# Merging the last two node-block rows of the tail into one interleaved step across SP, ACT, PE and DVE, with separate buffers for the final block

A Trainium2 kernel in raw Bass, reviewed for correctness before it was run.

## The reference

~~~python
import numpy as np
import jax
import jax.numpy as jnp
def _softmax(x, axis=-1):
    return jax.nn.softmax(x, axis=axis)
def _gelu(x):
    return jax.nn.gelu(x, approximate=True)
def _silu(x):
    return jax.nn.silu(x)
def _sigmoid(x):
    return jax.nn.sigmoid(x)
def _layernorm(x, axis=-1, eps=1e-05):
    m = jnp.mean(x, axis=axis, keepdims=True)
    v = jnp.var(x, axis=axis, keepdims=True)
    return (x - m) / jnp.sqrt(v + eps)
def _scatter_add(tgt, idx, src, axis=0):
    return tgt.at[idx].add(src)
def _segment_sum(src, seg, n):
    return jax.ops.segment_sum(src, seg, n)
kernel_name = 'mk_gnn_ffn_d1_gnn_r8_e6b54f'
def setup_inputs(seed: int=0):
    np.random.seed(seed)
    _w = jnp.asarray
    def _rec_inputs():
        import jax
        import jax.numpy as jnp
        _gk = jax.random.key(seed)
        x = -0.0006008 + 1.001 * jax.random.normal(jax.random.fold_in(_gk, 1), (6250, 256), jnp.float32)
        src = jax.random.randint(jax.random.fold_in(_gk, 2), (100000,), 0, 6250, jnp.int32)
        dst = jax.random.randint(jax.random.fold_in(_gk, 3), (100000,), 0, 6250, jnp.int32)
        _o = jnp.argsort(dst, stable=True)
        src = src[_o]
        dst = dst[_o]
        return (x, src, dst)
    x, src, dst = _rec_inputs()
    def _L0_gnn_setup():
        import jax, jax.numpy as jnp
        import numpy as np
        N_NODES = 1250
        N_EDGES = 40000
        D_IN = 256
        D_OUT = 256
        key = jax.random.key(seed)
        k1, k2, k3, k4 = jax.random.split(key, 4)
        x = jax.random.normal(k1, (N_NODES, D_IN), dtype=jnp.float32)
        edge_index = jax.random.randint(k2, (2, N_EDGES), 0, N_NODES, dtype=jnp.int64)
        weight = jax.random.normal(k3, (2 * D_IN, D_OUT), dtype=jnp.float32) / np.sqrt(2 * D_IN)
        bias = jax.random.normal(k4, (D_OUT,), dtype=jnp.float32)
        return {'x': x, 'edge_index': edge_index, 'weight': weight, 'bias': bias}
    _L0_gnn_all = _L0_gnn_setup()
    _L0_gnn_in = {k: v for k, v in _L0_gnn_all.items() if k in ('weight', 'bias')}
    del _L0_gnn_all
    def _L0_ffn_setup():
        import math
        import jax, jax.numpy as jnp
        import numpy as np
        CAPACITY_FACTOR = 1.25
        key = jax.random.key(seed)
        ks = jax.random.split(key, 5)
        B, L, D, F, E = (8, 1024, 256, 1024, 8)
        h = jax.random.normal(ks[0], (B, L, D), dtype=jnp.float32)
        gate_w = jax.random.normal(ks[1], (D, E), dtype=jnp.float32) * 0.02
        gate_b = jnp.zeros((E,), dtype=jnp.float32)
        w1 = jax.random.normal(ks[2], (E, D, F), dtype=jnp.float32) * (1.0 / math.sqrt(D))
        b1 = jnp.zeros((E, F), dtype=jnp.float32)
        w2 = jax.random.normal(ks[3], (E, F, D), dtype=jnp.float32) * (1.0 / math.sqrt(F))
        b2 = jnp.zeros((E, D), dtype=jnp.float32)
        return {'h': h, 'gate_w': gate_w, 'gate_b': gate_b, 'w1': w1, 'b1': b1, 'w2': w2, 'b2': b2}
    _L0_ffn_all = _L0_ffn_setup()
    _L0_ffn_in = {k: v for k, v in _L0_ffn_all.items() if k in ('gate_w', 'gate_b', 'w1', 'b1', 'w2', 'b2')}
    del _L0_ffn_all
    return {'x': x, 'src': src, 'dst': dst, 'L0_gnn_weight': _L0_gnn_in['weight'], 'L0_gnn_bias': _L0_gnn_in['bias'], 'L0_ffn_gate_w': _L0_ffn_in['gate_w'], 'L0_ffn_gate_b': _L0_ffn_in['gate_b'], 'L0_ffn_w1': _L0_ffn_in['w1'], 'L0_ffn_b1': _L0_ffn_in['b1'], 'L0_ffn_w2': _L0_ffn_in['w2'], 'L0_ffn_b2': _L0_ffn_in['b2']}
def reference(x, src, dst, L0_gnn_weight, L0_gnn_bias, L0_ffn_gate_w, L0_ffn_gate_b, L0_ffn_w1, L0_ffn_b1, L0_ffn_w2, L0_ffn_b2):
    import jax
    import jax.numpy as jnp
    def _L0_gnn_ref(x, edge_index, weight, bias):
        import jax, jax.numpy as jnp
        import numpy as np
        N_NODES = 1250
        N_EDGES = 40000
        D_IN = 256
        D_OUT = 256
        n = x.shape[0]
        src, dst = (edge_index[0], edge_index[1])
        summed = jax.ops.segment_sum(x[src], dst, num_segments=n)
        deg = jax.ops.segment_sum(jnp.ones_like(src, dtype=x.dtype), dst, num_segments=n)
        agg = summed / jnp.maximum(deg, 1.0)[:, None]
        out = jnp.concatenate([x, agg], axis=-1) @ weight
        out = out / jnp.linalg.norm(out, axis=-1, keepdims=True)
        return out + bias
    def _L0_ffn_ref(h, gate_w, gate_b, w1, b1, w2, b2):
        import math
        import jax, jax.numpy as jnp
        import numpy as np
        CAPACITY_FACTOR = 1.25
        B, L, D = h.shape
        E = gate_w.shape[1]
        T = B * L
        C = max(1, math.ceil(CAPACITY_FACTOR * T / E))
        x = h.reshape(T, D)
        logits = x @ gate_w + gate_b
        probs = jax.nn.softmax(logits, axis=-1)
        idx = jnp.argmax(probs, axis=-1)
        prb = jnp.take_along_axis(probs, idx[:, None], axis=1)[:, 0]
        one_hot = jax.nn.one_hot(idx, E, dtype=jnp.float32)
        pos = (jnp.cumsum(one_hot, axis=0) * one_hot).sum(-1).astype(jnp.int32) - 1
        kept = pos < C
        pos_safe = jnp.where(kept, pos, C)
        buf = jnp.zeros((E, C, D), dtype=h.dtype).at[idx, pos_safe].set(x, mode='drop')
        hmid = jax.nn.relu(jnp.einsum('ecd,edf->ecf', buf, w1) + b1[:, None, :])
        ybuf = jnp.einsum('ecf,efd->ecd', hmid, w2) + b2[:, None, :]
        pos_g = jnp.minimum(pos, C - 1)
        y_tok = ybuf[idx, pos_g] * (prb * kept)[:, None]
        y = y_tok.reshape(B, L, D)
        y = jnp.nan_to_num(y, nan=0.0, posinf=10000.0, neginf=-10000.0)
        return y
    edge_index = jnp.stack([src, dst])
    x = x + _L0_gnn_ref(_layernorm(x, axis=-1), edge_index, L0_gnn_weight, L0_gnn_bias)
    x = x + _L0_ffn_ref(_layernorm(x, axis=-1)[None], L0_ffn_gate_w, L0_ffn_gate_b, L0_ffn_w1, L0_ffn_b1, L0_ffn_w2, L0_ffn_b2)[0]
    return x
_drawn_inputs = setup_inputs
def setup_inputs(seed=0):
    import zlib
    import numpy as np
    out = dict(_drawn_inputs(seed))
    spreads = {'L0_ffn_gate_b': (0.0, 0.1), 'L0_ffn_b1': (0.0, 0.8), 'L0_ffn_b2': (0.0, 0.8)}
    factors = {}
    for name, (base, spread) in spreads.items():
        noise = np.random.default_rng([zlib.crc32(name.encode()), seed]).standard_normal(out[name].shape)
        drawn = base * np.exp(spread * noise) if base else spread * noise
        out[name] = jnp.asarray(drawn.astype(out[name].dtype))
    for name, factor in factors.items():
        out[name] = (out[name] * factor).astype(out[name].dtype)
    return out
~~~

## The kernel before

This version passed the check below.

Parts that the change does not touch are left out, as marked.

~~~python
import numpy as np
import concourse.bass as bass
from concourse import mybir
from contextlib import ExitStack
FP32 = mybir.dt.float32
BF16 = mybir.dt.bfloat16
I32 = mybir.dt.int32
I16 = mybir.dt.int16
ALU = mybir.AluOpType
ACT = mybir.ActivationFunctionType
AX = mybir.AxisListType.X
P = 128
N = 6250
D = 256
E_EDGES = 100000
NB = -(-N // P)
LAST = N - (NB - 1) * P
TQ = 4
QE = TQ * P
QH = 98
NQ = 2 * QH
QS = 4
FULLQ = E_EDGES // QE
TAIL = E_EDGES - FULLQ * QE
PAD_DST = 16383
GN = 32
GB = P // GN
XG = 7
XA = 6
LASTA = LAST // 16 * 16
ROWSA = (FULLQ - QH) // 16 * 16
NG = NB // XG
EX = 8
F = 1024
JF = F // P
KD = D // P
CAP = -(-5 * N // (4 * EX))
CH = -(-CAP // P)
SLOTS = CH * P
ROW = 260
C_OFF, C_RSTD, C_GATE, C_NODE = D, D + 1, D + 2, D + 3
EPS = 1e-5
AW = D + 1
GW = D + 2 * EX
TRIPS = NQ // QS
C0 = EX + 1
TABW = 2 * TRIPS + 6
PAIRS = (TRIPS - C0) // 2
LASTU = PAIRS + EX * CH
CODES = LASTU + 3
RV = EX + 1
CLEAR = 27 * AW
DISP_ROWS = EX * SLOTS + P
FAR = 1 << 20
KEPT = PAIRS
NRB = 7
REPLAYS = (7, 11, 15, KEPT - 1)
def gnn_moe_layer(nc, x, src, dst, gnn_w, gnn_b, gate_w, gate_b, w1, b1, w2, b2, out):
    ds = bass.ds
    xn_d = nc.dram_tensor("xn_d", (N, D), FP32, kind="Internal").ap()
    res_d = nc.dram_tensor("res_d", (KEPT * P, ROW), FP32, kind="Internal").ap()
    disp_d = nc.dram_tensor("disp_d", (DISP_ROWS, ROW), FP32, kind="Internal").ap()
    ctx = ExitStack()
    with ctx:
        def sb(name, shape, dt):
            return ctx.enter_context(nc.sbuf_tensor(name, shape, dt))
        def pb(name, shape):
            return ctx.enter_context(nc.psum_tensor(name, shape, FP32))
        def sem(name):
            return ctx.enter_context(nc.semaphore(name))
# ... lines 71 to 112 left out
        bn = sb("bn", [P, 6], FP32)
        xs = sb("xs", [P, ROW], FP32)
        ys = sb("ys", [P, ROW], FP32)
        b2_b = sb("b2_b", [P, D], FP32)
        hid = sb("hid", [P, F], FP32)
        hid_t = sb("hid_t", [P, JF, P], FP32)
        xc_t = hid_t[:, JF // 2:JF // 2 + KD, :]
        rbuf = ring[:, :, :].rearrange("p s c -> p (s c)")[:, 0:NRB * ROW].rearrange("p (s c) -> p s c", c=ROW)
        sent = sb("sent", [P, ROW], FP32)
        xl = sb("xl", [P, D], FP32)
        w1_flat = w1_sb[:, :, :].rearrange("p k f -> p (k f)")
        w2_flat = w2_sb[:, :, :].rearrange("p j f -> p (j f)")
        def carve(flat, at, n):
            return flat[:, at:at + n]
        XW = XG * D
        xin = [carve(w1_flat, g * XW, XW) for g in range(NG)]
        at = NG * XW
        bn1 = carve(w1_flat, at, XG * 6)
        mv1 = carve(w1_flat, at + 64, NG * XG * 2)
# ... lines 132 to 169 left out
        pool_turn = sem("pool_turn")
        sp_turn = sem("sp_turn")
        xin_in = [sem(f"xin_in{g}") for g in range(NG)]
        xin_rest = sem("xin_rest")
        var1_ready = sem("var1_ready")
        ln1_ready = sem("ln1_ready")
        rstd_ready = sem("rstd_ready")
        xn_dve = sem("xn_dve")
        acc_clear = sem("acc_clear")
        filler = sem("filler")
        xn_act = sem("xn_act")
        fill_out = sem("fill_out")
        tail_in = sem("tail_in")
        xn_out = sem("xn_out")
        stage_f = sem("stage_f")
        edges_t = sem("edges_t")
        edges_copied = sem("edges_copied")
        qblocks = sem("qblocks")
        qrow = sem("qrow")
# ... lines 189 to 246 left out
        def _(sp):
# ... lines 248 to 309 left out
            def load_node(t, known=None, rows=P):
                b = next_block(t, known)
                if not (isinstance(t, int) and t == 0):
                    sp.wait_ge(xb_free, t)
                sp.dma_start(xb[0:rows, :], x[ds(b, rows), :]).then_inc(xb_in, 16)
            def load_xs(u):
                sp.sem_inc(sp_turn, 1)
# ... lines 317 to 319 left out
            def keep_result(u):
                sp.wait_ge(res_ready, u + 1)
                sp.sem_inc(sp_turn, 1)
                sp.dma_start(res_d[ds(u * P, P), :], ys[:, :]).then_inc(res_kept, 16)
            def load_ys(u, kept=False):
                sp.load(code, ctab[0:1, ds(u, 1), :])
                first = sp.snap(code[0], min_val=0, max_val=EX * SLOTS)
# ... lines 327 to 336 left out
            def next_rows_in(t, u):
# ... lines 338 to 341 left out
                load_xs(u + 1)
            def trip(t, node=True, known=None, rows=P, next_known=None, next_rows=P, next_node=True, weights=False):
                if weights:
                    load_weights(t, 0)
                    load_weights(t, 1)
                if node:
# ... lines 348 to 350 left out
                    sp.wait_ge(x1_ready, t + 1)
                    sp.dma_start(out[ds(b, rows), :], row[0:rows, 0:D]).then_inc(x1_out, 16)
                    if next_node:
                        load_node(t + 1, next_known, next_rows)
# ... lines 355 to 372 left out
                load_ys(u, kept=True)
                trip(u * 2 + (C0 + 1))
            with sp.Fori(0, PAIRS - 1) as u:
                pair(u)
                sp.wait_ge(xc_ready, u + 1)
                sp.sem_inc(sp_turn, 1)
                next_rows_in(u * 2 + (C0 + 1), u)
            with sp.Fori(PAIRS - 1, PAIRS) as u:
                pair(u)
            sp.load([last], ends[0:1, 0:1])
            sp.reg_mov(t_reg, TRIPS)
            with sp.While(lambda: sp.snap(t_reg) + 1 < sp.snap(last)):
                trip(sp.snap(t_reg, min_val=TRIPS, max_val=TABW - 4))
                sp.reg_add(t_reg, t_reg, 1)
            trip(sp.snap(t_reg, min_val=TRIPS, max_val=TABW - 4), next_known=NB - 1, next_rows=LAST)
            sp.reg_add(t_reg, t_reg, 1)
            trip(sp.snap(t_reg, min_val=TRIPS, max_val=TABW - 3), known=NB - 1, rows=LAST, next_node=False)
            sp.reg_add(t_reg, t_reg, 2)
            sp.wait_ge(ends_ready, 1)
            sp.wait_ge(code_ready, PAIRS + 2)
            sp.wait_ge(xc_ready, PAIRS)
            sp.sem_inc(sp_turn, 1)
            sp.load([end], ends[0:1, 1:2])
            sp.reg_mov(u_reg, PAIRS)
# ... lines 397 to 399 left out
            with sp.While(lambda: sp.snap(u_reg) < sp.snap(end)):
                u = sp.snap(u_reg, min_val=PAIRS, max_val=LASTU)
                nxt, codes = sp.snap(u + 1), sp.snap(u + 3)
                sp.wait_ge(xc_ready, nxt)
                sp.sem_inc(sp_turn, 1)
                sp.wait_ge(code_ready, codes)
# ... lines 406 to 412 left out
        def _(pool):
# ... lines 414 to 428 left out
            pool.memset(g8[:, :, :], 0.0)
            pool.memset(ring[:, :, D:AW], 1.0).then_inc(pool_step, 1)
            pool.wait_ge(pool_step, 1)
            pool.affine_select(out=ident[:, :], in_=ident[:, :], compare_op=ALU.not_equal, fill=1.0,
# ... lines 433 to 582 left out
        def _(act):
# ... lines 584 to 595 left out
            rstd_start(0, 2)
            def edge_columns(m, to):
                for h, ps in enumerate((ps_a, ps_t)):
                    act.wait_ge(edges_t, 2 * m + h + 1)
                    act.activation(to[:, h * QH:(h + 1) * QH, :].rearrange("p q j -> p j q"),
                                   ps[:, 0:TQ, 0:QH], ACT.Copy).then_inc(edges_copied, 1)
            for g in range(NG):
                act.wait_ge(rstd_ready, g // 2 + 1)
                for b in range(XA):
                    c = g * XG + b
                    last = act.activation(xin[g][:, b * D:(b + 1) * D], xin[g][:, b * D:(b + 1) * D], ACT.Identity,
                                          scale=rstd1[:, c:c + 1], bias=off1[:, c:c + 1])
                last.then_inc(xn_act, 1)
                if g == 0:
                    edge_columns(0, src_t)
# ... lines 611 to 614 left out
                if g == 3:
                    edge_columns(1, dst_t)
                    act.wait_ge(edges_t, 5)
                    act.activation(b1_t[:, :], ps_a[:, 0, 0:EX * JF], ACT.Copy).then_inc(edges_copied, 1)
            def gather_rows(t, half):
                act.activation(idx[:, half * 2 * TQ:(half + 1) * 2 * TQ].rearrange("p (q j) -> p q j", j=TQ),
                               src_t[:, ds(t * QS + half * 2, 2), :], ACT.Copy).then_inc(idx_ready, 1)
            def extra_windows():
                v, v_end = (act.alloc_register(m) for m in ("window", "window_end"))
# ... lines 624 to 638 left out
            last, end, t_reg, u_reg = (act.alloc_register(n) for n in ("last_node_slot", "chunk_end", "slot", "chunk"))
            def prepare_node(t, known=None):
                if known is None:
                    act.load([blk], ntab[0:1, ds(t, 1)])
                    known = act.snap(blk, min_val=0, max_val=NB - 2)
                act.wait_ge(xb_in, 16 * (t + 1))
                act.wait_ge(deg_ready, t + 1)
                act.activation(cat[:, 0:D], xb[:, :], ACT.Identity, scale=rstd1[:, ds(known, 1)],
                               bias=off1[:, ds(known, 1)])
                act.activation(cat[:, D:2 * D], acc[:, ds(known * AW, D)], ACT.Identity, scale=sm[:, 21:22]
                               ).then_inc(cat_ready, 1)
            def late_row(t, node=True, next_node=True, next_known=None):
                if node:
                    act.wait_ge(cat_ps, t + 1)
                    act.activation(cat_t[:, :, :], ps_a[:, :, :], ACT.Copy).then_inc(catt_ready, 1)
                exponent(t)
                if node:
                    row_norm(t)
                    next_row(t)
                    if next_node:
                        prepare_node(t + 1, next_known)
            def chunk_columns(c):
                act.wait_ge(xc_ps, c)
                act.activation(cat_t[:, 0:KD, :], ps_a[:, 0:KD, :], ACT.Copy).then_inc(xct_ready, 1)
            def chunk(u):
                c = u + 1
                act.load(code, ctab[0:1, ds(u, 1), :])
                e = act.snap(code[1], min_val=0, max_val=EX - 1)
                hidden(c, 0)
                out_bias(c)
                hidden(c, 1, ps_q[0])
# ... lines 670 to 673 left out
            def chunk_rows(c):
                act.wait_ge(xs_in, 16 * c)
                act.activation(hid[:, 0:D], xs[:, 0:D], ACT.Identity, scale=xs[:, C_RSTD:C_RSTD + 1],
                               bias=xs[:, C_OFF:C_OFF + 1]).then_inc(xc_ready, 1)
            def out_bias(c):
                act.wait_ge(ys_in, 32 * c)
                act.activation(b2_b[:, :], b2_b[:, :], ACT.Identity, scale=ys[:, C_GATE:C_GATE + 1]
                               ).then_inc(bias_ready, 1)
            def exponent(t):
                act.wait_ge(logit_ready, t + 1)
                act.activation(g8[:, 1, :], g8[:, 0, :], ACT.Exp, scale=-1.0, bias=sm[:, 16:17],
                               accum_out=sm[:, 17:18])
                if not isinstance(t, int):
                    act.wait_ge(disp_out, 16 * t)
                act.activation(sent[:, :], row[:, :], ACT.Copy).then_inc(exp_ready, 1)
            def row_norm(t):
                act.wait_ge(z_ready, t + 1)
                act.activation(xl[:, :].rearrange("p (k d) -> p k d", k=KD), ps_a[:, 0:KD, :], ACT.Square,
                               accum_out=sm[:, 0:1])
                act.drain()
                rsqrt_start(sm[:, 2:3], sm[:, 0:1], sm[:, 1:2])
                act.drain()
                act.activation(sm[:, 3:4], sm[:, 0:1], ACT.Identity, scale=sm[:, 2:3])
                act.drain()
                act.activation(sm[:, 4:5], sm[:, 3:4], ACT.Identity, scale=sm[:, 2:3])
                act.drain()
                act.activation(sm[:, 5:6], sm[:, 4:5], ACT.Identity, scale=-0.5, bias=half3[:, :])
                act.drain()
                act.activation(sm[:, 6:7], sm[:, 5:6], ACT.Identity, scale=sm[:, 2:3]).then_inc(norm_ready, 1)
            def hidden(c, h, ps=ps_h):
                act.wait_ge(hid_ps, 2 * c - 1 + h)
                act.activation(hid[:, h * 512:(h + 1) * 512], ps[:, :], ACT.Copy).then_inc(hid_ready, 1)
            def relus(c, e, halves=range(2)):
                for h in halves:
# ... lines 708 to 711 left out
                    done.then_inc(hidt_ready, 1)
            def next_row(t):
                act.wait_ge(var2_ready, t + 1)
                rsqrt_start(sm[:, 12:13], sm[:, 9:10], sm[:, 11:12], eps_t[:, :]).then_inc(ln2_ready, 1)
            def trip(t, up=None, next_known=None):
                act.wait_ge(ring_free, t * QS * TQ + 2 * TQ)
                gather_rows(t, 1)
                if up is not None:
# ... lines 720 to 722 left out
                    e = act.snap(code[1], min_val=0, max_val=EX - 1)
                act.wait_ge(cat_ps, t + 1)
                act.activation(cat_t[:, :, :], ps_a[:, :, :], ACT.Copy).then_inc(catt_ready, 1)
                if up is not None:
                    act.wait_ge(xc_ps, c)
                    act.activation(xc_t, ps_t[:, 0:KD, :], ACT.Copy).then_inc(xct_ready, 1)
                    out_bias(c)
                exponent(t)
# ... lines 731 to 745 left out
            act.wait_ge(fill_out, 16 * CH)
            with act.Fori(0, PAIRS) as u:
                trip(u * 2 + C0, up=u)
                trip(u * 2 + (C0 + 1))
            act.load([last], ends[0:1, 0:1])
            act.reg_mov(t_reg, TRIPS)
            with act.While(lambda: act.snap(t_reg) + 1 < act.snap(last)):
                late_row(act.snap(t_reg, min_val=TRIPS, max_val=TABW - 4))
                act.reg_add(t_reg, t_reg, 1)
            late_row(act.snap(t_reg, min_val=TRIPS, max_val=TABW - 3), next_known=NB - 1)
            act.reg_add(t_reg, t_reg, 1)
            late_row(act.snap(t_reg, min_val=TRIPS, max_val=TABW - 2), next_node=False)
            act.reg_add(t_reg, t_reg, 1)
            late_row(act.snap(t_reg, min_val=TRIPS, max_val=TABW - 1), node=False)
            act.wait_ge(ends_ready, 1)
            act.load([end], ends[0:1, 1:2])
            act.reg_mov(u_reg, PAIRS)
            chunk_rows(PAIRS + 1)
            chunk_columns(PAIRS + 1)
            with act.While(lambda: act.snap(u_reg) < act.snap(end)):
                chunk(act.snap(u_reg, min_val=PAIRS, max_val=LASTU))
                act.reg_add(u_reg, u_reg, 1)
            out_bias(act.snap(u_reg) + 1)
        @block.tensor
        def _(pe):
# ... lines 771 to 775 left out
            def edge_transposes(m, staged):
                for h, ps in enumerate((ps_a, ps_t)):
# ... lines 778 to 780 left out
                    for j in range(TQ):
                        last = pe.transpose(ps[:, j, 0:QH], staged[0:QH, h * QE + j * P:h * QE + (j + 1) * P],
                                            ident[0:QH, 0:QH])
                    last.then_inc(edges_t, 1)
            edge_transposes(0, src_f)
            pe.wait_ge(const_in, 16 * 4)
# ... lines 787 to 789 left out
            for k in range(KD):
                last = pe.transpose(ps_q[1][:, k * P:(k + 1) * P], gb_sb[:, k * P:(k + 1) * P], ident[:, :])
            last.then_inc(gate_ps, 1)
            pe.wait_ge(qblocks, 1)
            for m in range(6):
                to = ps_b[0:1, m * QH:(m + 1) * QH] if m < 4 else ps_h[0:1, (m - 4) * QH:(m - 3) * QH]
                last = pe.matmul(to, qmf[0:QH, m:m + 1], ident[0:QH, 0:QH],
                                 start=True, stop=True)
            last.then_inc(qrow, 1)
            edge_transposes(1, dst_f)
            pe.wait_ge(b1_in, 16)
            pe.wait_ge(edges_copied, 3)
            pe.transpose(ps_a[:, 0, 0:EX * JF], b1_r, ident[0:EX * JF, 0:EX * JF]).then_inc(edges_t, 1)
            pe.wait_ge(gate_t, 1)
            for j, left in enumerate([[t[:, j * P:(j + 1) * P] for t in gw_t] for j in range(2 * KD)]
                                     + [[gb_t[:, k * P:(k + 1) * P] for k in range(KD)], [ones_f[:, :]] * KD]):
                for k in range(KD):
                    last = pe.matmul(ps_t[:, 4, j * EX:(j + 1) * EX], left[k], gw_sb[:, k, D + EX:GW],
                                     start=(k == 0), stop=(k == KD - 1), skip_group_check=True)
            last.then_inc(gate_ps, 1)
            pe.wait_ge(vrow, 1)
            pe.matmul(ps_b[:, 0:TABW], one_row[:, 0:P], tabs[3][:, 0:TABW], start=True, stop=True
# ... lines 812 to 834 left out
            def quad(t, k, between):
                ps = ps_q[k % 2]
                pe.wait_ge(sel_ready, t * QS + k + 1)
                for j in range(TQ):
                    pe.wait_ge(gathered[(k % 2) * TQ + j], 16 * (2 * t + k // 2 + 1))
                    mm = pe.matmul(ps[:, 0:AW], sel[:, k % 2, j, :], ring[:, (k % 2) * TQ + j, 0:AW],
                                   start=(j == 0), stop=(j == TQ - 1), skip_group_check=True)
                    mm.then_inc(ring_free, 1)
                    if j == TQ - 1:
                        pe.matmul(ps[:, AW + 1:AW + 2], ones[:, :], ones[:, 0:1], start=True, stop=True,
                                  skip_group_check=True).then_inc(visit_done, 1)
                    if j < len(between):
                        between[j]()
            def trip(t, u=None, quads=True, node=True, up_half=False, down_half=False, rows=P):
                c = None if u is None else u + 1
                def load_expert():
                    pe.load(code, ctab[0:1, ds(u, 1), :])
                def expert():
                    return pe.snap(code[1], min_val=0, max_val=EX - 1)
                def cat_transposes():
                    pe.wait_ge(cat_ready, t + 1)
                    for k in range(2 * KD):
                        last_ = pe.transpose(ps_a[:, k, :], cat[:, k * P:(k + 1) * P], ident[:, :])
                    last_.then_inc(cat_ps, 1)
                def xc_transposes(c=c, to=ps_t):
                    pe.wait_ge(xc_ready, c)
                    for k in range(KD):
                        last_ = pe.transpose(to[:, k, :], hid[:, k * P:(k + 1) * P], ident[:, :])
                    last_.then_inc(xc_ps, 1)
                def linear(h):
                    if h == 0:
                        pe.wait_ge(catt_ready, t + 1)
                    for k in (2 * h, 2 * h + 1):
                        last_ = pe.matmul(z_gate, cat_t[:, k, :], gw_sb[:, k, :],
                                          start=(k == 0), stop=(k == 2 * KD - 1))
                    if h == 1:
                        last_.then_inc(z_ready, 1)
                def up(h):
                    if h == 0:
                        pe.wait_ge(xct_ready, c)
                    elif quads:
                        pe.wait_ge(hid_ready, 2 * c - 1)
                    to = ps_q[0] if h and not quads else ps_h
                    for k in range(KD):
                        last_ = pe.matmul(to[:, :], (xc_t if quads else cat_t)[:, k, :],
                                          w1_sb[:, k, ds(expert() * F + h * 512, 512)],
                                          start=(k == 0), stop=(k == KD - 1))
                    last_.then_inc(hid_ps, 1)
                def hid_transposes(h):
                    pe.wait_ge(hid_ready, 2 * c - 1 + h)
                    for j in range(h * 4, h * 4 + 4):
                        last_ = pe.transpose(ps_t[:, j, :], hid[:, j * P:(j + 1) * P], ident[:, :])
                    last_.then_inc(hidt_ps, 1)
                def down(js):
                    for j in js:
                        if j == 0:
                            pe.wait_ge(y_read, c)
                        if j % 4 == 0:
                            pe.wait_ge(hidt_ready, 2 * c - 1 + j // 4)
                        last_ = pe.matmul(ps_y[:, 0:D], hid_t[:, j, :], w2_sb[:, j, ds(expert() * D, D)],
                                          start=(j == 0), stop=(j == JF - 1))
                    if js[-1] == JF - 1:
                        last_.then_inc(y_ready, 1)
                def counts():
                    pe.wait_ge(hot_ready, t + 1)
                    pe.matmul(ps_b[:, D:D + EX], tri[0:rows, :], hot[0:rows, :], start=True, stop=True)
                    pe.matmul(ps_b[:, D + EX:D + 2 * EX], ones[0:rows, :], hot[0:rows, :],
                              start=True, stop=True).then_inc(count_ps, 1)
                def steps(*parts_):
                    def run():
                        for on, f, *args in parts_:
                            if on:
                                f(*args)
# ... lines 908 to 918 left out
                         steps((up_half, hid_transposes, 0)),
                         steps((up_half, up, 1), (down_half, down, (4, 5, 6, 7)))],
                        [steps(),
                         steps((up_half, hid_transposes, 1)),
                         steps(),
                         steps()]]
                if quads:
                    for k in range(QS):
                        quad(t, k, plan[k])
                elif u is None:
                    steps((node, cat_transposes), (True, counts), (node, linear, 0), (node, linear, 1))()
                else:
                    steps((True, load_expert), (True, up, 0), (True, up, 1),
                          (True, hid_transposes, 0), (True, hid_transposes, 1), (True, down, range(JF // 2)),
                          (True, xc_transposes, c + 1, ps_a), (True, down, range(JF // 2, JF)))()
            with pe.Fori(0, C0) as t:
                trip(t)
            pe.wait_ge(weights_in, 16 * EX * (KD + JF // 4))
            with pe.Fori(0, PAIRS) as u:
                trip(u * 2 + C0, u, up_half=True)
                trip(u * 2 + (C0 + 1), u, down_half=True)
            pe.load([last], ends[0:1, 0:1])
            pe.reg_mov(t_reg, TRIPS)
            with pe.While(lambda: pe.snap(t_reg) < pe.snap(last) + 1):
                trip(pe.snap(t_reg, min_val=TRIPS, max_val=TABW - 2), quads=False)
                pe.reg_add(t_reg, t_reg, 1)
            trip(pe.snap(t_reg, min_val=TRIPS, max_val=TABW - 1), quads=False, node=False, rows=LAST)
            pe.wait_ge(ends_ready, 1)
            pe.load([end], ends[0:1, 1:2])
            pe.reg_mov(u_reg, PAIRS)
            pe.wait_ge(xc_ready, PAIRS + 1)
            for k in range(KD):
                columns = pe.transpose(ps_a[:, k, :], hid[:, k * P:(k + 1) * P], ident[:, :])
            columns.then_inc(xc_ps, 1)
            with pe.While(lambda: pe.snap(u_reg) < pe.snap(end)):
                trip(None, pe.snap(u_reg, min_val=PAIRS, max_val=LASTU), quads=False, node=False)
                pe.reg_add(u_reg, u_reg, 1)
        @block.vector
        def _(dve):
# ... lines 958 to 990 left out
            def gate_columns():
                dve.wait_ge(gate_ps, 1)
                dve.tensor_copy(gw_t[0], ps_y[:, :])
                dve.tensor_copy(gw_t[1], ps_q[0][:, :])
                dve.tensor_copy(gb_t, ps_q[1][:, 0:D]).then_inc(gate_t, 1)
            def gate_consts():
                dve.wait_ge(gate_ps, 2)
# ... lines 998 to 1167 left out
            def turn(t, k):
                s = (k + 1) % 2
                dve.drain()
                if k == 0:
                    dve.wait_ge(cat_ready, t + 1)
                dve.wait_ge(visit_done, t * QS + k + 1)
                add(s)
                selection(dve.snap(t * QS + k + 1, min_val=0, max_val=NQ), s).then_inc(sel_ready, 1)
                dve.load(pending[s], qtab[0:1, ds(t * QS + k + 1, 1), :])
            def block_of(t, known):
                if known is None:
                    dve.load([blk], ntab[0:1, ds(t, 1)])
                    return dve.snap(blk, min_val=0, max_val=NB - 2)
                return known
            def prepare_node(t, known=None):
                c = block_of(t, known)
                def s0():
                    dve.tensor_scalar(sm[:, 21:22], acc[:, ds(c * AW + D, 1)], 1.0, None, ALU.max)
                    dve.reciprocal(sm[:, 20:21], rstd1[:, ds(c, 1)])
                def s1():
                    dve.reciprocal(sm[:, 21:22], sm[:, 21:22]).then_inc(deg_ready, 1)
                return [s0, s1]
            def chains(*steps):
                steps = [list(c) for c in steps if c]
                for r in range(max([len(c) for c in steps], default=0)):
# ... lines 1193 to 1197 left out
            def nothing():
                pass
            def finish_row(t):
                def s0():
                    dve.wait_ge(count_ps, t + 1)
                    dve.tensor_tensor(g8[:, 6, :], ps_b[:, D:D + EX], seen[:, :], ALU.add)
                    dve.tensor_scalar(sm[:, 24:25], sm[:, 19:20], float(-SLOTS), float((EX + RV) * SLOTS - 1),
                                      ALU.mult, ALU.add)
                def s1():
                    dve.tensor_tensor(g8[:, 6, :], g8[:, 6, :], hot[:, :], ALU.mult)
                    dve.tensor_tensor(seen[:, :], ps_b[:, D + EX:D + 2 * EX], seen[:, :], ALU.add)
                def s2():
                    dve.tensor_reduce(sm[:, 22:23], g8[:, 6, :], AX, ALU.max)
                    dve.wait_ge(exp_ready, t + 1)
                    dve.reciprocal(sent[:, C_GATE:C_GATE + 1], sm[:, 17:18])
                def s3():
                    dve.tensor_scalar(sm[:, 23:24], sm[:, 22:23], float(CAP), float(EX * SLOTS), ALU.is_gt, ALU.mult)
                    dve.tensor_tensor(sm[:, 24:25], sm[:, 22:23], sm[:, 24:25], ALU.add)
                def s4():
                    dve.tensor_tensor(slot[:, :], sm[:, 23:24], sm[:, 24:25], ALU.add).then_inc(row_ready, 1)
                return [s0, s1, s2, s3, s4]
            def new_row(t, known):
                z = ps_a[:, :, :].rearrange("p k d -> p (k d)")
                def s0():
                    dve.wait_ge(norm_ready, t + 1)
                    dve.wait_ge(exp_ready, t + 1)
                    dve.wait_ge(x1_out, 16 * (t + 1))
                    dve.scalar_tensor_tensor(out=row[:, 0:D], in0=z[:, 0:D], scalar=sm[:, 6:7], in1=xb[:, :],
                                             op0=ALU.mult, op1=ALU.add).then_inc(xb_free, 1)
                    dve.tensor_copy(row[:, C_NODE:C_NODE + 1], node_id[:, ds(known, 1)])
                    dve.scalar_tensor_tensor(out=g8[:, 2, :], in0=z[:, D + EX:GW], scalar=sm[:, 20:21],
                                             in1=gate_c[:, 0:EX], op0=ALU.mult, op1=ALU.add)
                def s1():
                    dve.tensor_tensor(row[:, 0:D], row[:, 0:D], gb_sb[:, :], ALU.add).then_inc(x1_ready, 1)
                    dve.scalar_tensor_tensor(out=g8[:, 2, :], in0=z[:, D:D + EX], scalar=sm[:, 6:7],
                                             in1=g8[:, 2, :], op0=ALU.mult, op1=ALU.add)
                def s2():
# ... lines 1235 to 1241 left out
                return [s0, s1, s2, s3, s4]
            def normalise_row(t):
                def s0():
                    dve.wait_ge(ln2_ready, t + 1)
                    dve.scalar_tensor_tensor(out=sm[:, 13:14], in0=sm[:, 10:11], scalar=sm[:, 12:13],
                                             in1=sm[:, 12:13], op0=ALU.mult, op1=ALU.mult)
                    dve.tensor_scalar(sm[:, 14:15], sm[:, 8:9], sm[:, 12:13], -1.0, ALU.mult, ALU.mult)
                def s1():
                    dve.tensor_scalar(sm[:, 13:14], sm[:, 13:14], -0.5, 1.5, ALU.mult, ALU.add)
                    dve.scalar_tensor_tensor(out=g8[:, 2, :], in0=gate_c[:, EX:2 * EX], scalar=sm[:, 26:27],
# ... lines 1252 to 1255 left out
                return [s0, s1, s2]
            def route(t):
                def s0():
                    dve.scalar_tensor_tensor(out=g8[:, 0, :], in0=g8[:, 2, :], scalar=row[:, C_RSTD:C_RSTD + 1],
                                             in1=gateb_sb[:, :], op0=ALU.mult, op1=ALU.subtract)
                def s1():
                    dve.tensor_reduce(sm[:, 16:17], g8[:, 0, :], AX, ALU.min).then_inc(logit_ready, 1)
                def s2():
# ... lines 1264 to 1271 left out
                return [s0, s1, s2, s3, s4]
            def choose(u, whole=True):
                least = float(P) if whole else 1.0
                have, cand, hit, take, full = (g8[0:1, r, :] for r in (4, 5, 4, 7, 7))
                def s0():
                    dve.scalar_tensor_tensor(out=have, in0=seen[0:1, :], scalar=float(CAP), in1=taken[:, :],
                                             op0=ALU.min, op1=ALU.subtract)
                    if whole:
                        dve.tensor_scalar(full, seen[0:1, :], float(CAP), float(P - 1), ALU.is_ge, ALU.mult)
                def top_up():
                    dve.tensor_tensor(have, have, full, ALU.add)
                def s1():
                    dve.scalar_tensor_tensor(out=cand, in0=have, scalar=least, in1=rev[0:1, :],
                                             op0=ALU.is_ge, op1=ALU.mult)
# ... lines 1286 to 1305 left out
            def result(u, t=None):
                c = u + 1
                y, keep, lim = b2_b, cat[:, 0:D], cat[:, D:2 * D]
                def s0():
                    if t is not None:
                        dve.wait_ge(cat_ps, t + 1)
                    dve.wait_ge(y_ready, c)
                    dve.wait_ge(bias_ready, c)
# ... lines 1314 to 1329 left out
                return [s0, s2, s3, s4, s5, s6, s7]
            def trip(t, pick=None, take=None):
                known = dve.snap(blk, min_val=0, max_val=NB - 2)
                picks = [] if pick is None else choose(pick)
                turn(t, 0)
                chains(route(t), picks[:5])
                turn(t, 1)
                chains([] if take is None else result(take, t), picks[5:])
                turn(t, 2)
                chains(new_row(t, known), finish_row(t))
                turn(t, 3)
                dve.drain()
                chains(prepare_node(t + 1), normalise_row(t))
            def late_row(t, known=None, node=True, next_node=True, next_known=None):
                if known is None and node:
                    known = dve.snap(blk, min_val=0, max_val=NB - 2)
                dve.drain()
                chains(route(t))
                dve.drain()
                chains(finish_row(t))
                if node:
                    dve.drain()
                    chains(new_row(t, known))
                    dve.drain()
                    chains(normalise_row(t))
                    if next_node:
                        chains(prepare_node(t + 1, next_known))
            extra_windows()
            dve.wait_ge(const_in, 16 * 4)
            chains(prepare_node(0))
            dve.reg_mov(pending[1][0], 0)
            dve.reg_mov(pending[1][1], 0)
            dve.load(pending[0], qtab[0:1, 0:1, :])
            selection(0, 0).then_inc(sel_ready, 1)
            with dve.Fori(0, EX) as t:
                trip(t)
# ... lines 1366 to 1370 left out
            dve.drain()
            dve.wait_ge(visit_done, NQ + 1)
            add((NQ - 1) % 2)
            dve.drain()
            dve.load([last], ends[0:1, 0:1])
            dve.reg_mov(t_reg, TRIPS)
            with dve.While(lambda: dve.snap(t_reg) + 1 < dve.snap(last)):
                late_row(dve.snap(t_reg, min_val=TRIPS, max_val=TABW - 4))
                dve.reg_add(t_reg, t_reg, 1)
            late_row(dve.snap(t_reg, min_val=TRIPS, max_val=TABW - 4), next_known=NB - 1)
            dve.reg_add(t_reg, t_reg, 1)
            late_row(dve.snap(t_reg, min_val=TRIPS, max_val=TABW - 3), known=NB - 1, next_node=False)
            dve.reg_add(t_reg, t_reg, 1)
            late_row(dve.snap(t_reg, min_val=TRIPS, max_val=TABW - 2), node=False)
            dve.scalar_tensor_tensor(out=taken[:, :], in0=g8[0:1, 4, :], scalar=float(-P), in1=taken[:, :],
                                     op0=ALU.mult, op1=ALU.add)
            dve.drain()
            dve.tensor_scalar(g8[0:1, 4, :], seen[0:1, :], float(CAP), float(P - 1), ALU.min, ALU.add)
            dve.drain()
            dve.tensor_copy(left_i, g8[0:1, 4, :])
            dve.drain()
            dve.tensor_scalar(left_i, left_i, 7, None, ALU.logical_shift_right)
# ... lines 1393 to 1414 left out
_INS = ["x", "src", "dst", "L0_gnn_weight", "L0_gnn_bias", "L0_ffn_gate_w", "L0_ffn_gate_b",
        "L0_ffn_w1", "L0_ffn_b1", "L0_ffn_w2", "L0_ffn_b2"]
def kernel(**inputs):
# ... lines 1418 to 1421 left out
    for name in _INS:
        a = np.ascontiguousarray(inputs[name])
        arrays[f"in_{name}"] = a
        args.append(nc.dram_tensor(f"in_{name}", a.shape, mybir.dt.from_np(a.dtype), kind="ExternalInput").ap())
    args.append(nc.dram_tensor("out_0", (N, D), FP32, kind="ExternalOutput").ap())
# ... lines 1427 to 1430 left out
~~~

## The change

After the paired trips, the last full node block and the short final block (106 rows) used to run strictly one after the other through `xb` and `ps_a`. The change overlaps them. The final block's input is loaded early into the idle `xs` buffer (`x_last`), its features are prepared while the previous row is still being projected, its transposes go to `ps_h` and its projection to `ps_q[1]`. New `last_rows` routines on ACT and DVE and a `both` branch on PE replace two `late_row`/`trip` calls, and the semaphore numbering stays as it was.

~~~diff
--- before.py
+++ after.py
@@ -118,8 +118,9 @@
         hid_t = sb("hid_t", [P, JF, P], FP32)
         xc_t = hid_t[:, JF // 2:JF // 2 + KD, :]
         rbuf = ring[:, :, :].rearrange("p s c -> p (s c)")[:, 0:NRB * ROW].rearrange("p (s c) -> p s c", c=ROW)
         sent = sb("sent", [P, ROW], FP32)
+        x_last = xs[:, 0:D]
         xl = sb("xl", [P, D], FP32)
         w1_flat = w1_sb[:, :, :].rearrange("p k f -> p (k f)")
         w2_flat = w2_sb[:, :, :].rearrange("p j f -> p (j f)")
         def carve(flat, at, n):
@@ -175,8 +176,9 @@
         ln1_ready = sem("ln1_ready")
         rstd_ready = sem("rstd_ready")
         xn_dve = sem("xn_dve")
         acc_clear = sem("acc_clear")
+        last_in = sem("last_in")
         filler = sem("filler")
         xn_act = sem("xn_act")
         fill_out = sem("fill_out")
         tail_in = sem("tail_in")
@@ -378,14 +380,17 @@
                 sp.sem_inc(sp_turn, 1)
                 next_rows_in(u * 2 + (C0 + 1), u)
             with sp.Fori(PAIRS - 1, PAIRS) as u:
                 pair(u)
+            sp.wait_ge(xc_ready, PAIRS)
+            sp.sem_inc(sp_turn, 1)
+            sp.dma_start(xs[0:LAST, 0:D], x[(NB - 1) * P:(NB - 1) * P + LAST, :]).then_inc(last_in, 16)
             sp.load([last], ends[0:1, 0:1])
             sp.reg_mov(t_reg, TRIPS)
             with sp.While(lambda: sp.snap(t_reg) + 1 < sp.snap(last)):
                 trip(sp.snap(t_reg, min_val=TRIPS, max_val=TABW - 4))
                 sp.reg_add(t_reg, t_reg, 1)
-            trip(sp.snap(t_reg, min_val=TRIPS, max_val=TABW - 4), next_known=NB - 1, next_rows=LAST)
+            trip(sp.snap(t_reg, min_val=TRIPS, max_val=TABW - 4), next_node=False)
             sp.reg_add(t_reg, t_reg, 1)
             trip(sp.snap(t_reg, min_val=TRIPS, max_val=TABW - 3), known=NB - 1, rows=LAST, next_node=False)
             sp.reg_add(t_reg, t_reg, 2)
             sp.wait_ge(ends_ready, 1)
@@ -656,8 +661,25 @@
                     row_norm(t)
                     next_row(t)
                     if next_node:
                         prepare_node(t + 1, next_known)
+            def last_rows(t):
+                act.wait_ge(cat_ps, t + 1)
+                act.activation(cat_t[:, :, :], ps_a[:, :, :], ACT.Copy).then_inc(catt_ready, 1)
+                exponent(t)
+                act.wait_ge(last_in, 16)
+                act.wait_ge(deg_ready, t + 2)
+                act.activation(cat[:, 0:D], x_last, ACT.Identity, scale=rstd1[:, NB - 1:NB], bias=off1[:, NB - 1:NB])
+                act.activation(cat[:, D:2 * D], acc[:, (NB - 1) * AW:(NB - 1) * AW + D], ACT.Identity,
+                               scale=sm[:, 21:22]).then_inc(cat_ready, 1)
+                row_norm(t)
+                act.wait_ge(cat_ps, t + 2)
+                act.activation(cat_t[:, :, :].rearrange("p k d -> p (k d)"), ps_h[:, :], ACT.Copy
+                               ).then_inc(catt_ready, 1)
+                next_row(t)
+                exponent(t + 1)
+                row_norm(t + 1, ps_q[1][:, 0:D])
+                next_row(t + 1)
             def chunk_columns(c):
                 act.wait_ge(xc_ps, c)
                 act.activation(cat_t[:, 0:KD, :], ps_a[:, 0:KD, :], ACT.Copy).then_inc(xct_ready, 1)
             def chunk(u):
@@ -685,12 +707,11 @@
                                accum_out=sm[:, 17:18])
                 if not isinstance(t, int):
                     act.wait_ge(disp_out, 16 * t)
                 act.activation(sent[:, :], row[:, :], ACT.Copy).then_inc(exp_ready, 1)
-            def row_norm(t):
+            def row_norm(t, z=ps_a[:, 0:KD, :].rearrange("p k d -> p (k d)")):
                 act.wait_ge(z_ready, t + 1)
-                act.activation(xl[:, :].rearrange("p (k d) -> p k d", k=KD), ps_a[:, 0:KD, :], ACT.Square,
-                               accum_out=sm[:, 0:1])
+                act.activation(xl[:, :], z, ACT.Square, accum_out=sm[:, 0:1])
                 act.drain()
                 rsqrt_start(sm[:, 2:3], sm[:, 0:1], sm[:, 1:2])
                 act.drain()
                 act.activation(sm[:, 3:4], sm[:, 0:1], ACT.Identity, scale=sm[:, 2:3])
@@ -751,12 +772,10 @@
             act.reg_mov(t_reg, TRIPS)
             with act.While(lambda: act.snap(t_reg) + 1 < act.snap(last)):
                 late_row(act.snap(t_reg, min_val=TRIPS, max_val=TABW - 4))
                 act.reg_add(t_reg, t_reg, 1)
-            late_row(act.snap(t_reg, min_val=TRIPS, max_val=TABW - 3), next_known=NB - 1)
-            act.reg_add(t_reg, t_reg, 1)
-            late_row(act.snap(t_reg, min_val=TRIPS, max_val=TABW - 2), next_node=False)
-            act.reg_add(t_reg, t_reg, 1)
+            last_rows(act.snap(t_reg, min_val=TRIPS, max_val=TABW - 3))
+            act.reg_add(t_reg, t_reg, 2)
             late_row(act.snap(t_reg, min_val=TRIPS, max_val=TABW - 1), node=False)
             act.wait_ge(ends_ready, 1)
             act.load([end], ends[0:1, 1:2])
             act.reg_mov(u_reg, PAIRS)
@@ -844,29 +863,29 @@
                         pe.matmul(ps[:, AW + 1:AW + 2], ones[:, :], ones[:, 0:1], start=True, stop=True,
                                   skip_group_check=True).then_inc(visit_done, 1)
                     if j < len(between):
                         between[j]()
-            def trip(t, u=None, quads=True, node=True, up_half=False, down_half=False, rows=P):
+            def trip(t, u=None, quads=True, node=True, up_half=False, down_half=False, rows=P, both=False):
                 c = None if u is None else u + 1
                 def load_expert():
                     pe.load(code, ctab[0:1, ds(u, 1), :])
                 def expert():
                     return pe.snap(code[1], min_val=0, max_val=EX - 1)
-                def cat_transposes():
+                def cat_transposes(t=t, to=ps_a[:, :, :].rearrange("p k d -> p (k d)")):
                     pe.wait_ge(cat_ready, t + 1)
                     for k in range(2 * KD):
-                        last_ = pe.transpose(ps_a[:, k, :], cat[:, k * P:(k + 1) * P], ident[:, :])
+                        last_ = pe.transpose(to[:, k * P:(k + 1) * P], cat[:, k * P:(k + 1) * P], ident[:, :])
                     last_.then_inc(cat_ps, 1)
                 def xc_transposes(c=c, to=ps_t):
                     pe.wait_ge(xc_ready, c)
                     for k in range(KD):
                         last_ = pe.transpose(to[:, k, :], hid[:, k * P:(k + 1) * P], ident[:, :])
                     last_.then_inc(xc_ps, 1)
-                def linear(h):
+                def linear(h, t=t, to=z_gate):
                     if h == 0:
                         pe.wait_ge(catt_ready, t + 1)
                     for k in (2 * h, 2 * h + 1):
-                        last_ = pe.matmul(z_gate, cat_t[:, k, :], gw_sb[:, k, :],
+                        last_ = pe.matmul(to, cat_t[:, k, :], gw_sb[:, k, :],
                                           start=(k == 0), stop=(k == 2 * KD - 1))
                     if h == 1:
                         last_.then_inc(z_ready, 1)
                 def up(h):
@@ -894,9 +913,9 @@
                         last_ = pe.matmul(ps_y[:, 0:D], hid_t[:, j, :], w2_sb[:, j, ds(expert() * D, D)],
                                           start=(j == 0), stop=(j == JF - 1))
                     if js[-1] == JF - 1:
                         last_.then_inc(y_ready, 1)
-                def counts():
+                def counts(t=t):
                     pe.wait_ge(hot_ready, t + 1)
                     pe.matmul(ps_b[:, D:D + EX], tri[0:rows, :], hot[0:rows, :], start=True, stop=True)
                     pe.matmul(ps_b[:, D + EX:D + 2 * EX], ones[0:rows, :], hot[0:rows, :],
                               start=True, stop=True).then_inc(count_ps, 1)
@@ -924,8 +943,12 @@
                          steps()]]
                 if quads:
                     for k in range(QS):
                         quad(t, k, plan[k])
+                elif both:
+                    steps((True, cat_transposes), (True, linear, 0), (True, counts), (True, linear, 1),
+                          (True, cat_transposes, t + 1, ps_h), (True, linear, 0, t + 1, ps_q[1][:, 0:GW]),
+                          (True, linear, 1, t + 1, ps_q[1][:, 0:GW]), (True, counts, t + 1))()
                 elif u is None:
                     steps((node, cat_transposes), (True, counts), (node, linear, 0), (node, linear, 1))()
                 else:
                     steps((True, load_expert), (True, up, 0), (True, up, 1),
@@ -938,11 +961,13 @@
                 trip(u * 2 + C0, u, up_half=True)
                 trip(u * 2 + (C0 + 1), u, down_half=True)
             pe.load([last], ends[0:1, 0:1])
             pe.reg_mov(t_reg, TRIPS)
-            with pe.While(lambda: pe.snap(t_reg) < pe.snap(last) + 1):
-                trip(pe.snap(t_reg, min_val=TRIPS, max_val=TABW - 2), quads=False)
+            with pe.While(lambda: pe.snap(t_reg) + 1 < pe.snap(last)):
+                trip(pe.snap(t_reg, min_val=TRIPS, max_val=TABW - 4), quads=False)
                 pe.reg_add(t_reg, t_reg, 1)
+            trip(pe.snap(t_reg, min_val=TRIPS, max_val=TABW - 3), quads=False, both=True)
+            pe.reg_add(t_reg, t_reg, 2)
             trip(pe.snap(t_reg, min_val=TRIPS, max_val=TABW - 1), quads=False, node=False, rows=LAST)
             pe.wait_ge(ends_ready, 1)
             pe.load([end], ends[0:1, 1:2])
             pe.reg_mov(u_reg, PAIRS)
@@ -1215,15 +1240,14 @@
                     dve.tensor_tensor(sm[:, 24:25], sm[:, 22:23], sm[:, 24:25], ALU.add)
                 def s4():
                     dve.tensor_tensor(slot[:, :], sm[:, 23:24], sm[:, 24:25], ALU.add).then_inc(row_ready, 1)
                 return [s0, s1, s2, s3, s4]
-            def new_row(t, known):
-                z = ps_a[:, :, :].rearrange("p k d -> p (k d)")
+            def new_row(t, known, z=ps_a[:, :, :].rearrange("p k d -> p (k d)"), x_in=xb):
                 def s0():
                     dve.wait_ge(norm_ready, t + 1)
                     dve.wait_ge(exp_ready, t + 1)
                     dve.wait_ge(x1_out, 16 * (t + 1))
-                    dve.scalar_tensor_tensor(out=row[:, 0:D], in0=z[:, 0:D], scalar=sm[:, 6:7], in1=xb[:, :],
+                    dve.scalar_tensor_tensor(out=row[:, 0:D], in0=z[:, 0:D], scalar=sm[:, 6:7], in1=x_in[:, :],
                                              op0=ALU.mult, op1=ALU.add).then_inc(xb_free, 1)
                     dve.tensor_copy(row[:, C_NODE:C_NODE + 1], node_id[:, ds(known, 1)])
                     dve.scalar_tensor_tensor(out=g8[:, 2, :], in0=z[:, D + EX:GW], scalar=sm[:, 20:21],
                                              in1=gate_c[:, 0:EX], op0=ALU.mult, op1=ALU.add)
@@ -1339,9 +1363,9 @@
                 chains(new_row(t, known), finish_row(t))
                 turn(t, 3)
                 dve.drain()
                 chains(prepare_node(t + 1), normalise_row(t))
-            def late_row(t, known=None, node=True, next_node=True, next_known=None):
+            def late_row(t, known=None, node=True, next_known=None):
                 if known is None and node:
                     known = dve.snap(blk, min_val=0, max_val=NB - 2)
                 dve.drain()
                 chains(route(t))
@@ -1351,10 +1375,36 @@
                     dve.drain()
                     chains(new_row(t, known))
                     dve.drain()
                     chains(normalise_row(t))
-                    if next_node:
-                        chains(prepare_node(t + 1, next_known))
+                    chains(prepare_node(t + 1, next_known))
+            def last_degree(t):
+                def s0():
+                    dve.wait_ge(cat_ready, t + 1)
+                    dve.tensor_scalar(sm[:, 21:22], acc[:, (NB - 1) * AW + D:NB * AW], 1.0, None, ALU.max)
+                def s1():
+                    dve.reciprocal(sm[:, 21:22], sm[:, 21:22]).then_inc(deg_ready, 1)
+                return [s0, s1]
+            def last_deviation():
+                dve.reciprocal(sm[:, 20:21], rstd1[:, NB - 1:NB])
+            def last_rows(t):
+                known = dve.snap(blk, min_val=0, max_val=NB - 2)
+                dve.drain()
+                chains(last_degree(t), route(t))
+                dve.drain()
+                chains(finish_row(t))
+                dve.drain()
+                chains(new_row(t, known))
+                dve.drain()
+                chains(normalise_row(t), [last_deviation])
+                dve.drain()
+                chains(route(t + 1))
+                dve.drain()
+                chains(finish_row(t + 1))
+                dve.drain()
+                chains(new_row(t + 1, NB - 1, ps_q[1], x_last))
+                dve.drain()
+                chains(normalise_row(t + 1))
             extra_windows()
             dve.wait_ge(const_in, 16 * 4)
             chains(prepare_node(0))
             dve.reg_mov(pending[1][0], 0)
@@ -1376,12 +1426,10 @@
             dve.reg_mov(t_reg, TRIPS)
             with dve.While(lambda: dve.snap(t_reg) + 1 < dve.snap(last)):
                 late_row(dve.snap(t_reg, min_val=TRIPS, max_val=TABW - 4))
                 dve.reg_add(t_reg, t_reg, 1)
-            late_row(dve.snap(t_reg, min_val=TRIPS, max_val=TABW - 4), next_known=NB - 1)
-            dve.reg_add(t_reg, t_reg, 1)
-            late_row(dve.snap(t_reg, min_val=TRIPS, max_val=TABW - 3), known=NB - 1, next_node=False)
-            dve.reg_add(t_reg, t_reg, 1)
+            last_rows(dve.snap(t_reg, min_val=TRIPS, max_val=TABW - 4))
+            dve.reg_add(t_reg, t_reg, 2)
             late_row(dve.snap(t_reg, min_val=TRIPS, max_val=TABW - 2), node=False)
             dve.scalar_tensor_tensor(out=taken[:, :], in0=g8[0:1, 4, :], scalar=float(-P), in1=taken[:, :],
                                      op0=ALU.mult, op1=ALU.add)
             dve.drain()
~~~

## The check

The check is the build for the chip, then a run in the instruction-level simulator with its race detector on. The run must end, and the outputs must be finite and agree with the reference within bounds. The ways it can end:

A. it passes
B. a data race: two accesses to the same memory (SBUF, PSUM or DRAM) that nothing orders, a PSUM bank conflict among them
C. a semaphore race: a wait that different increments can meet, or an increment or clear that is not ordered with a wait and can change what the wait sees
D. deadlock or hang: instructions wait on each other for ever, whether the build finds the cycle, the simulator stops, or the run times out
E. NaN or inf turns up in an output or on the way
F. wrong values: finite, but they differ from the reference by more than the check allows
G. a read of memory that was never written or still holds another tile's data, or an access out of bounds
H. the build refuses the kernel: no space, an operand or instruction that the hardware rules do not allow, or a check of the builder such as low-precision accumulation
I. the chip stops the program with an error

## The review, before the run

Let T = `last` - 1. Constants: NB = 49, LAST = 106, TRIPS = 49, PAIRS = 20, GW = 272.

**`xs` used as `x_last` (least trusted).** The previous reader is ACT `chunk_rows(c)`, which increments `xc_ready`. SP issues only `load_xs(0..PAIRS-1)` before the tail, and the new DMA sits behind `sp.wait_ge(xc_ready, PAIRS)`, so chunk 20 has been read.
- ACT reads `x_last` after `act.wait_ge(last_in, 16)`. `last_in` has one producer and one DMA.
- DVE reads it in `new_row(t + 1, NB - 1, ps_q[1], x_last)` after `norm_ready` T+2, which follows ACT's wait through `cat_ready`, `catt_ready` and `z_ready`.
- The tail refill of `xs` follows SP's `trip(known=NB - 1)`. That trip waits `x1_ready` T+2, incremented in `new_row` s1, after s0 read `x_last`.
- Rows 106..127 keep chunk 20's data. They were written, and ACT waited for that load, so they are not unwritten memory. Around pair 19 about 45 blocks are routed against 19 chunks taken, so a whole chunk of real rows is expected. `counts` in the last trip still uses `rows=LAST`. An all-zero stale row could give a zero norm, but only in padding; this is unlikely.

**`sp_turn`.** It gets one extra increment. No visible code waits on it. The existing pattern places it after a wait, and the new code repeats that.

**`cat` and `cat_t`.** ACT rewrites `cat` only after `cat_ps` T+1, when PE has transposed row T. `cat_t` is rewritten after `cat_ps` T+2, which PE raises behind both linear halves of T.

**`sm[:, 20:22]`.** `last_degree` waits `cat_ready` T+1, so ACT has finished with the old `sm[:, 21:22]`. The old `sm[:, 20:21]` is still needed by `new_row(T)`, so `last_deviation` runs after it and a drain. `trip` already ran `prepare_node` beside `normalise_row`, so `normalise_row` does not need the old value. The visible finish, route and row steps leave column 21 alone.

**PSUM banks.**
- `ps_h`: last read by ACT `hidden`, and PE waited on that `hid_ready` in `hid_transposes(1)`. In the tail, `up(0)` reuses it after PE has seen `catt_ready` T+2.
- `ps_q[1]`: last read by DVE's final `add`. That precedes `deg_ready` T+2, then ACT's `cat_ready` T+2, then PE. 272 columns fit a bank.
- `ps_a` for row T is read by ACT, then by DVE after `norm_ready`. PE does not touch it again until the tail's chunk transposes.
- `ps_b`: `counts(t + 1)` waits `hot_ready` T+2, which follows `finish_row(T)`.
- The group open in `ps_a` while `counts` writes `ps_b` is in another bank.

**Counts.** PE formerly ran node trips up to t = `last`. It now loops to `last` - 2, handles T and T+1 in `both`, and adds 2 before the `node=False` trip at `last` + 1. ACT, DVE and SP agree. T and T+1 give two increments each of `cat_ready`, `cat_ps`, `catt_ready`, `z_ready`, `deg_ready`, `hot_ready`, `count_ps`, `exp_ready` and `norm_ready`. SP drops one `xb` load and ACT drops the matching `xb_in` wait. The extra `xb_free` increment has no later waiter.

**Deadlock walk.**
- ACT: the copy for T needs `cat_ps` T+1. `exponent(T)` needs `logit_ready`. The `cat` rewrite needs `deg_ready` T+2, and DVE gives that in the same rounds as `route(T)`.
- PE `counts(T)` needs only `hot_ready` T+1, so `z_ready` and `norm_ready` follow.
- DVE `normalise_row(T)` needs `ln2_ready`. ACT reaches it after `cat_ps` T+2, which needs only `cat_ready` T+2, already given.
- `exponent(T+1)` waits `disp_out` 16(T+1), from the dispatch that `finish_row(T)` triggers. `new_row(T+1)` waits for SP's output of row T. No cycle was found.

**`row`, `sent`, `sm[:, 6:7]`, `sm[:, 12:13]`, `sm[:, 16:17]`.** The same `exp_ready`, `x1_out`, `logit_ready` and `var2_ready` waits protect both rows. `exponent(T+1)` starts only after DVE has used row T's norm.

**Shapes and build.** `ps_a` and `cat_t` flatten to 512 columns and match `ps_h[:, :]`. `row_norm` now takes 256 flat columns in and out. The defaults `t=t` and `to=z_gate` bind when `trip` runs. `acc[:, (NB - 1) * AW + D:NB * AW]` is one column. The DMA of rows 6144..6249 is in bounds.

**Numerics.** The matmul order and the norm formula are unchanged.

Chances: A 86%, B 4%, C 1%, D 3%, E 1%, F 2%, G 1%, H 2%, I 0%.

Forecast: A

## The result

The version produced NaN or inf.

~~~text
NonfiniteError: dt.float32@sm_set:[[32, 128], [1, 1]]_acted has 22 nonfinite elements, 17.1875%
~~~

## The repair

A later version passed the same check. Against the failing version:

~~~diff
--- before.py
+++ after.py
@@ -378,18 +378,19 @@
                 pair(u)
                 sp.wait_ge(xc_ready, u + 1)
                 sp.sem_inc(sp_turn, 1)
                 next_rows_in(u * 2 + (C0 + 1), u)
             with sp.Fori(PAIRS - 1, PAIRS) as u:
                 pair(u)
             sp.wait_ge(xc_ready, PAIRS)
             sp.sem_inc(sp_turn, 1)
             sp.dma_start(xs[0:LAST, 0:D], x[(NB - 1) * P:(NB - 1) * P + LAST, :]).then_inc(last_in, 16)
+            sp.dma_start(xs[LAST:P, 0:D], x[0:P - LAST, :]).then_inc(last_in, 16)
             sp.load([last], ends[0:1, 0:1])
             sp.reg_mov(t_reg, TRIPS)
             with sp.While(lambda: sp.snap(t_reg) + 1 < sp.snap(last)):
                 trip(sp.snap(t_reg, min_val=TRIPS, max_val=TABW - 4))
                 sp.reg_add(t_reg, t_reg, 1)
             trip(sp.snap(t_reg, min_val=TRIPS, max_val=TABW - 4), next_node=False)
             sp.reg_add(t_reg, t_reg, 1)
             trip(sp.snap(t_reg, min_val=TRIPS, max_val=TABW - 3), known=NB - 1, rows=LAST, next_node=False)
             sp.reg_add(t_reg, t_reg, 2)
@@ -660,19 +661,19 @@
                 if node:
                     row_norm(t)
                     next_row(t)
                     if next_node:
                         prepare_node(t + 1, next_known)
             def last_rows(t):
                 act.wait_ge(cat_ps, t + 1)
                 act.activation(cat_t[:, :, :], ps_a[:, :, :], ACT.Copy).then_inc(catt_ready, 1)
                 exponent(t)
-                act.wait_ge(last_in, 16)
+                act.wait_ge(last_in, 32)
                 act.wait_ge(deg_ready, t + 2)
                 act.activation(cat[:, 0:D], x_last, ACT.Identity, scale=rstd1[:, NB - 1:NB], bias=off1[:, NB - 1:NB])
                 act.activation(cat[:, D:2 * D], acc[:, (NB - 1) * AW:(NB - 1) * AW + D], ACT.Identity,
                                scale=sm[:, 21:22]).then_inc(cat_ready, 1)
                 row_norm(t)
                 act.wait_ge(cat_ps, t + 2)
                 act.activation(cat_t[:, :, :].rearrange("p k d -> p (k d)"), ps_h[:, :], ACT.Copy
                                ).then_inc(catt_ready, 1)
                 next_row(t)
~~~

## Which parts matter

Each of these was run through the same check:

- only the part of the repair at lines 387 to 387 (from `sp.load([last], ends[0:1, 0:1])`) of the failing version: failed with a semaphore race ("SemaphoreRace: Activation (I-1983) waits for semaphore $121 last_in >= 16, which can be met by SP (I-465) (incremented it to 16) and also by SP (I-466) (incremented it to 32): on hardware the wait may pass after either.")
- only the part of the repair at lines 669 to 669 (from `act.wait_ge(last_in, 16)`) of the failing version: deadlocked ("DeadlockException: Deadlock detected! / simulate(): machine quiescent with 33 timeline(s) still parked — deadlock: /   core 0 I-1267: parked on SemWait { wait: SyncWait { sync_type: semaphore, id: 173, ant_name: Some("row_ready"), wait_mode: sem_ge_reg, wait_value: None, wait_reg: Some("Pool_tmp_1264") }, receive_overhead_ns: 8 }")

## Why

The fault is the partial load of the final block into `xs`, followed by a full-height read.

SP loads `xs[0:LAST, 0:D]` with LAST = 106. ACT then reads `x_last`, which is `xs[:, 0:D]`, on all 128 partitions. Partitions 106..127 therefore still hold what the last chunk load put there. That is 128 - 106 = 22 rows, and the message counts 22 nonfinite elements of 128 (17.1875%) in one column of `sm`.

Before the change the final block was loaded the same way, with `xb[0:rows, :]` and rows = LAST. The 22 padding rows of `xb` then held the preceding node block, which is ordinary nonzero input. `xs` holds dispatched chunk rows, which carry no such guarantee.

The constants show how this can happen. CAP is 977, CH is 8 and SLOTS is 1024. Seven chunks hold 896 tokens, so an expert filled to capacity has 81 tokens in its eighth chunk, and rows 81..127 of that chunk are never dispatched.

`choose`, as far as it is shown, lets such a chunk be taken during the pairs. `full` adds P - 1 once `seen` reaches CAP, so 81 + 127 = 208 passes the test against P. All 22 rows can therefore be undispatched filler.

The likely chain is as follows.
- The message names `sm` and an activation result, not `cat`, so the values read from `xs` were probably finite.
- `row_norm` passes no epsilon to `rsqrt_start(sm[:, 2:3], sm[:, 0:1], sm[:, 1:2])`, unlike `next_row`, which passes `eps_t`.
- If a padding row of `x_last` is zero, its offset is zero and no edges reach it, then its projection is zero. Its sum of squares is zero and the inverse root is not finite.
- Row T has 128 real rows, so exactly 22 nonfinite elements point to the padding of the final block, whose sum of squares `row_norm(t + 1, ps_q[1][:, 0:D])` takes.

Three things are not settled: the content of the filler, which chunk the last pair took, and the column of `sm`. The filler code and `rsqrt_start` are left out, and the message prints no offset.

The repair adds `sp.dma_start(xs[LAST:P, 0:D], x[0:P - LAST, :])`, which fills the 22 rows with real input rows. It also raises ACT's wait to `act.wait_ge(last_in, 32)`. The DMA is the cure. It restores what `xb` gave by its history: nonzero, finite padding. It does not merely hide the report. Results for those rows are still not wanted, since SP stores only the first `rows` = LAST rows to `out`.

The wait is the necessary partner, as the runs of parts show.
- With the DMA alone, `last_in` has two DMAs of 16 behind a wait for 16. The tool reports a semaphore race, because either DMA can meet the wait.
- With the wait alone, `last_in` never passes 16, and the run deadlocks. ACT stands at its `last_in` wait in `last_rows`, before `row_norm(t)`. DVE's `new_row(t)` waits for `norm_ready`, which that `row_norm` would raise. The next `row_ready` comes from `finish_row(t + 1)`, later in DVE's code. The one line printed is Pool parked on `row_ready`, which fits.

The `ps_h` and `ps_q[1]` placement, the PE loop bounds and the `sm` column ordering are unchanged by the repair and have nothing to do with the fault.

## On a chip

The same rows would be stale on a chip, so, if the chain above is right, a nonfinite norm is likely there too in partitions 106..127. By the VectorE skill page each partition is an independent lane and only 106 rows are stored, so the stored rows need not be harmed directly. Whether a nonfinite `slot` or `sent` row reaches the dispatch scatter lies in code left out, so harm there is open; no chip run is shown.

## The review in hindsight

The review found the right rows and named the mechanism, then chose A and gave E 1%.

The step that most likely failed: "Around pair 19 about 45 blocks are routed against 19 chunks taken, so a whole chunk of real rows is expected." It assumed that a taken chunk is full. The shown `full` and `top_up` lines let a capped expert's short chunk through. With CAP = 977 and P = 128, that chunk has 81 real rows, so rows 106..127 are all filler. The arithmetic was available before any run.

The second step: "An all-zero stale row could give a zero norm, but only in padding; this is unlikely." Padding was treated as harmless, yet the stated check covers nonfinite values in the run, and `row_norm` works on all 128 partitions with no epsilon.

"They were written" answered the unwritten-memory question alone; the numeric question was raised and then dismissed as unlikely.

The counts, the bank reuse and the deadlock walk fit the outcome: the repair touches none of them apart from the `last_in` count, which only its own extra DMA made necessary.

## What to carry to other kernels

When a short block moves to another buffer, ask what the rows beyond its length hold in the new buffer, not only whether they were ever written. Here `xb` left ordinary rows behind, while `xs` was left with values that ended in 22 nonfinite elements of `sm`. Follow those rows through every full-height reciprocal or inverse root that lacks an epsilon, because the simulator objects to nonfinite values even in rows that are never stored. When a second DMA is added to fill the rest, raise the wait on the shared semaphore to the full count.
